# A change to a kernel

A Trainium2 kernel in Tile for eight cores. Each change is traced through the code before it is run; then its result is given, and at the end why.

## The inputs

From the reference program:

~~~python
kernel_name = 'mk_hybrid_d1_jaxref_r8_a6402f'
~~~

The reference program's inputs, by name, type and shape, before any split over the cores:

~~~text
L0_attn_a_x: bfloat16 [16, 512, 128]
L0_attn_a_w_in: bfloat16 [384, 128]
L0_attn_a_b_in: bfloat16 [384]
L0_attn_a_w_out: bfloat16 [128, 128]
L0_attn_a_b_out: bfloat16 [128]
L0_attn_b_Wqkv: bfloat16 [384, 128]
L0_attn_b_Wo: bfloat16 [128, 128]
L0_attn_b_log_xi: bfloat16 [16]
L0_attn_b_pi_gate_logit: bfloat16 [16]
L0_attn_b_e_gate_logit: bfloat16 [16]
L0_ffn_gate_w: bfloat16 [16, 128]
L0_ffn_Wg: bfloat16 [16, 256, 128]
L0_ffn_Wu: bfloat16 [16, 256, 128]
L0_ffn_Wd: bfloat16 [16, 128, 256]
L0_ffn_Ws_g: bfloat16 [256, 128]
L0_ffn_Ws_u: bfloat16 [256, 128]
L0_ffn_Ws_d: bfloat16 [128, 256]
~~~

## The kernel

This version passes the check below. Parts that the changes do not touch are left out, as marked.

~~~python
import math
import numpy as np
import concourse.bass as bass
import concourse.tile as tile
from concourse import mybir
F32 = mybir.dt.float32
BF = mybir.dt.bfloat16
HF = mybir.dt.float16
I32 = mybir.dt.int32
AF = mybir.ActivationFunctionType
OP = mybir.AluOpType
AX = mybir.AxisListType
NB = 2
H = 16
RS8 = 1.0 / math.sqrt(8.0)
NEG = -30000.0
BOUND = 60.0
MAGIC = 12582912.0
def input_shard_spec():
    return {"L0_attn_a_x": (("core_a", "core_b", "hbm"), None, None)}
def _consts():
    p = np.arange(128)
    ident = np.eye(128, dtype=np.float32)
    tri = (p[:, None] <= p[None, :]).astype(np.float32)
    ones = np.ones((128, 128), np.float32)
# ... lines 26 to 29 left out
    iota1 = np.broadcast_to((np.arange(64) + 1.0)[None, :], (128, 64))
# ... lines 31 to 40 left out
def kernel(tc, ins, outs):
    nc = tc.nc
    V, A, G, T, S = nc.vector, nc.scalar, nc.gpsimd, nc.tensor, nc.sync
# ... lines 44 to 49 left out
    with es:
        cp = es.enter_context(tc.tile_pool(name="cp", bufs=1))
        wp = es.enter_context(tc.tile_pool(name="wp", bufs=2))
        pp = es.enter_context(tc.tile_pool(name="pp", bufs=2, space=bass.MemoryType.PSUM))
        def PW(name="W"):
            return pp.tile([128, 512], F32, name="pw", tag="W", bufs=3)
        def PWB():
            return pp.tile([128, 1024], HF, name="pwb", tag="W", bufs=3)
        def PS2():
            return pp.tile([128, 2, 512], F32, name="ps2", tag="S", bufs=2)
        PX = ins["L0_attn_a_x"]
        xs_all = cp.tile([128, NB, 128], BF, name="xs")
        S.dma_start(out=xs_all[:], in_=PX[:, :, :].rearrange("b (p r) d -> p b r d", r=4)[:, :, 0, :])
        xs = [xs_all[:, b:b + 1, :] for b in range(NB)]
        cf = cp.tile([128, cf_np.shape[1]], F32, name="cf")
        S.dma_start(out=cf[:], in_=cf_d[:, :])
        winT = cp.tile([128, 1, 384], BF, name="winT")
        S.dma_start_transpose(out=winT[:], in_=ins["L0_attn_a_w_in"][:, :])
        binb = cp.tile([128, 384], BF, name="binb")
        S.dma_start(out=binb[:], in_=ins["L0_attn_a_b_in"][:].unsqueeze(0).to_broadcast([128, 384]))
        cb = cp.tile([128, cb_np.shape[1]], HF, name="cb")
        S.dma_start(out=cb[:], in_=cb_d[:, :])
        gv = cp.tile([128, 3, 16], BF, name="gv")
        for i, nm in enumerate(["L0_attn_b_pi_gate_logit", "L0_attn_b_e_gate_logit", "L0_attn_b_log_xi"]):
            S.dma_start(out=gv[:, i, :], in_=ins[nm][:].unsqueeze(0).to_broadcast([128, 16]))
        woaT = cp.tile([128, 1, 128], BF, name="woaT")
        S.dma_start_transpose(out=woaT[:], in_=ins["L0_attn_a_w_out"][:, :])
        bout = cp.tile([1, 128], BF, name="bout")
        S.dma_start(out=bout[:], in_=ins["L0_attn_a_b_out"][:].unsqueeze(0))
        xb_all = cp.tile([128, NB, 4, 128], BF, name="xb")
        S.dma_start(out=xb_all[:], in_=PX[:, :, :].rearrange("b (j p) d -> p b j d", p=128))
        xb = [xb_all[:, b] for b in range(NB)]
        gwT = cp.tile([128, 1, 16], BF, name="gwT")
        S.dma_start_transpose(out=gwT[:], in_=ins["L0_ffn_gate_w"][:, :])
        wqkvT = cp.tile([128, 1, 384], BF, name="wqkvT")
        S.dma_start_transpose(out=wqkvT[:], in_=ins["L0_attn_b_Wqkv"][:, :])
        wobT = cp.tile([128, 1, 128], BF, name="wobT")
        S.dma_start_transpose(out=wobT[:], in_=ins["L0_attn_b_Wo"][:, :])
        wsg = cp.tile([128, 1, 256], BF, name="wsg")
        S.dma_start_transpose(out=wsg[:], in_=ins["L0_ffn_Ws_g"][:, :])
        wsu = cp.tile([128, 1, 256], BF, name="wsu")
        S.dma_start_transpose(out=wsu[:], in_=ins["L0_ffn_Ws_u"][:, :])
        wsd = cp.tile([128, 2, 128], BF, name="wsd")
        S.dma_start_transpose(out=wsd[:], in_=ins["L0_ffn_Ws_d"][:, :])
        wgT = cp.tile([128, 1, 4096], BF, name="wgT")
        S.dma_start_transpose(out=wgT[:], in_=ins["L0_ffn_Wg"][:, :, :].rearrange("e f d -> (e f) d"))
        wuT = cp.tile([128, 1, 4096], BF, name="wuT")
        S.dma_start_transpose(out=wuT[:], in_=ins["L0_ffn_Wu"][:, :, :].rearrange("e f d -> (e f) d"))
        wdT = cp.tile([128, 2, 2048], BF, name="wdT")
        S.dma_start_transpose(out=wdT[:], in_=ins["L0_ffn_Wd"][:, :, :].rearrange("e d f -> (e d) f"))
        o = 0
        def take(w):
            nonlocal o
            r = cb[:, o:o + w]
            o += w
            return r
        ident = take(128)
        tri = take(128)
        ones = take(128)
# ... lines 109 to 112 left out
        iota1 = take(64).rearrange("p (s t) -> p s t", t=2).unsqueeze(1).to_broadcast([128, 16, 32, 2])
        ind = take(512)
        identf = cf[:, 0:128]
# ... lines 116 to 119 left out
        zeros = cp.tile([1, 288], HF, name="zeros")
        G.memset(zeros[:], 0.0)
        QK, VA = [], []
        for b in range(NB):
            t = cp.tile([128, 4, 2, 16, 32], HF, name=f"QK{b}")
            V.memset(t[:].rearrange("p j c h r -> p (j c h r)"), 0.0)
            QK.append(t)
            v = cp.tile([128, 4, 16, 9], HF, name=f"VA{b}")
            G.memset(v[:], 1.0)
            VA.append(v)
        gw32 = cp.tile([128, 16], F32, name="gw32")
        G.tensor_copy(gw32[:], gwT[:, 0, :])
        win32 = cp.tile([128, 384], F32, name="win32")
        G.tensor_copy(win32[:], winT[:, 0, :])
        woa32 = cp.tile([128, 128], F32, name="woa32")
        G.tensor_copy(woa32[:], woaT[:, 0, :])
        def layernorm(x, nb, outb, out32=None):
            st = wp.tile([128, 4, 6], F32, name="st")
            mv = wp.tile([128, 4, 2], F32, name="mv")
            for j in range(nb):
                V.bn_stats(st[:, j, :], x[:, j, :])
            for j in range(nb):
                V.bn_aggr(mv[:, j, :], st[:, j, :])
            ve = wp.tile([128, 4], F32, name="ve")
            V.tensor_scalar(ve[:, 0:nb], mv[:, 0:nb, 1], 1e-5, None, op0=OP.add)
            rs = wp.tile([128, 4], F32, name="rs")
            G.tensor_tensor(rs[:, 0:nb], ve[:, 0:nb], mhalf[:, 0:nb], op=OP.pow)
            for j in range(nb):
                dst = out32 if out32 is not None else outb
                V.tensor_scalar(dst[:, j, :], x[:, j, :], mv[:, j, 0:1], rs[:, j:j + 1],
                                op0=OP.subtract, op1=OP.mult)
            if out32 is not None and outb is not None:
                G.tensor_copy(outb[:, 0:nb, :], out32[:, 0:nb, :])
        def attn_a(b):
            xn = wp.tile([128, 1, 128], F32, name="xna")
# ... lines 155 to 158 left out
            xnT = wp.tile([128, 128], F32, name="xnaT")
# ... lines 160 to 163 left out
            qkv = wp.tile([128, 48, 8], F32, name="qkva")
            V.tensor_tensor(qkv[:].rearrange("p h d -> p (h d)"), pq[:, 0:384], binb[:], op=OP.add)
            qk = wp.tile([128, 32, 32], HF, name="qka")
# ... lines 167 to 173 left out
            va = wp.tile([128, 16, 17], HF, name="vaa")
# ... lines 175 to 181 left out
            qkT = wp.tile([128, 8, 128], HF, name="qkaT")
            V.tensor_copy(qkT[:], ptq[:].rearrange("p (a b) -> p a b", b=128))
            def QT(h, sg_):
                return qkT[32 * (h % 4):32 * (h % 4) + 24, h // 4, 64 * sg_:64 * sg_ + 64]
            def KT(h, sg_):
                return qkT[32 * (h % 4):32 * (h % 4) + 24, 4 + h // 4, 64 * sg_:64 * sg_ + 64]
            mx = wp.tile([128, 4, 4], F32, name="mxa")
# ... lines 189 to 207 left out
            qT2 = wp.tile([128, 4, 128], HF, name="qaT2")
            V.tensor_copy(qT2[:], ptq2[:, 0:512].rearrange("p (a b) -> p a b", b=128))
            pT = wp.tile([128, 4, 4, 64], HF, name="pTa")
# ... lines 211 to 233 left out
            rc = wp.tile([128, 16], F32, name="rca")
            V.reciprocal(rc[:], pov[:, :, 16])
            ol = wp.tile([128, 16, 8], F32, name="ola")
            V.tensor_copy(ol[:], pov[:, :, 8:16])
            on = wp.tile([128, 16, 8], F32, name="ona")
# ... lines 239 to 243 left out
            oT = wp.tile([128, 128, 4], F32, name="oTa")
# ... lines 245 to 252 left out
            y = wp.tile([128, 4, 128], F32, name="x1", tag=f"x1_{b}", bufs=1)
            V.tensor_tensor(y[:], pr[:].rearrange("p (j d) -> p j d", d=128), xb[b], op=OP.add)
            x1[b] = y
        def ffn(b, x, li, y=None):
            h32 = wp.tile([128, 4, 128], F32, name="h32", bufs=1)
            hb = wp.tile([128, 4, 128], HF, name="hb")
            layernorm(x, 4, hb, h32)
            if li == 1:
                x16 = wp.tile([128, 4, 128], HF, name="x16")
                G.tensor_copy(x16[:], x[:])
            pt = PW()
            for j in range(4):
                T.transpose(pt[:, 128 * j:128 * j + 128], h32[:, j, :], identf)
            hT32 = wp.tile([128, 512], F32, name="hT32", bufs=1)
            A.copy(hT32[:], pt[:])
            hT = wp.tile([128, 512], HF, name="hT")
            V.tensor_copy(hT[:], pt[:])
            yield
            pl = PW()
            lg = pl[:, 0:64].rearrange("p (j e) -> p j e", e=16)
            for j in range(4):
                T.matmul(lg[:, j, :], hT32[:, 128 * j:128 * j + 128], gw32[:], start=True, stop=True)
            mx = wp.tile([128, 4], F32, name="mxg")
            V.tensor_reduce(out=mx[:], in_=lg, axis=AX.X, op=OP.max)
            lm = wp.tile([128, 4, 16], F32, name="lm")
            V.tensor_tensor(lm[:], lg, mx[:].unsqueeze(2).to_broadcast([128, 4, 16]), op=OP.subtract)
            ex = wp.tile([128, 4, 16], F32, name="ex")
            A.activation(out=ex[:], in_=lm[:], func=AF.Exp)
            sm = wp.tile([128, 4], F32, name="smg")
            V.tensor_reduce(out=sm[:], in_=ex[:], axis=AX.X, op=OP.add)
            rc = wp.tile([128, 4], F32, name="rcg")
            V.reciprocal(rc[:], sm[:])
            sc = wp.tile([128, 2, 2, 16], F32, name="sc")
            V.tensor_tensor(sc[:].rearrange("p b a e -> p a b e"), ex[:].rearrange("p (a b) e -> p a b e", b=2),
                            rc[:].rearrange("p (a b) -> p a b", b=2).unsqueeze(3).to_broadcast([128, 2, 2, 16]),
                            op=OP.mult)
            scb = wp.tile([128, 2, 2, 16], HF, name="scb")
# ... lines 290 to 292 left out
            for par in range(2):
                T.transpose(ps[0:32, 128 * par:128 * par + 128], sc[:, par].rearrange("p a e -> p (a e)"), identf)
            scT = wp.tile([32, 256], F32, name="scT")
            V.tensor_copy(scT[:], ps[0:32, 0:256])
            top = wp.tile([32, 64], F32, name="top")
            wk = wp.tile([32, 256], F32, name="wk")
            cur = scT
            for r in range(8):
                yield
# ... lines 302 to 305 left out
            yield
            tsw = wp.tile([32, 64], F32, name="tsw")
            V.stream_shuffle(tsw[:], top[:], [(i + 16) % 32 for i in range(32)])
            tm = wp.tile([32, 64], F32, name="tm")
            V.tensor_tensor(tm[:], top[:], tsw[:, ::-1], op=OP.max)
            thr = wp.tile([32, 1], F32, name="thr")
            V.tensor_reduce(out=thr[:], in_=tm[:], axis=AX.X, op=OP.min)
            msk = wp.tile([32, 256], HF, name="msk")
# ... lines 314 to 316 left out
            for par in range(2):
                T.transpose(pm[:, 32 * par:32 * par + 32], msk[:, 128 * par:128 * par + 128], ident[0:32, 0:32])
            mt = wp.tile([128, 2, 2, 16], HF, name="mt")
            V.tensor_copy(mt[:].rearrange("p a b e -> p b a e"),
                          pm[:, 0:64].rearrange("p (b a e) -> p b a e", b=2, a=2))
            mtv = mt[:].rearrange("p a b e -> p (a b) e")
            pc = PW()
            pos = pc[:, 0:64].rearrange("p (j e) -> p j e", e=16)
            for i in range(3):
                T.matmul(pos[:, i + 1:4, :], ones, mtv[:, i:i + 1, :].to_broadcast([128, 3 - i, 16]),
                         start=(i == 0), stop=False, skip_group_check=True)
            T.matmul(pc[:, 0:64], tri, mt[:].rearrange("p a b e -> p (a b e)"), start=False, stop=True,
                     skip_group_check=True)
            yield
            pmk = wp.tile([128, 4, 16, 2], HF, name="pmk")
            V.tensor_tensor(pmk[:], pos.unsqueeze(3).to_broadcast([128, 4, 16, 2]),
                            mtv.unsqueeze(3).to_broadcast([128, 4, 16, 2]), op=OP.mult)
            sel = wp.tile([128, 4, 16, 64], HF, name="sel")
            for j in range(4):
                yield
                V.tensor_tensor(sel[:, j].rearrange("p e (s t) -> p e s t", t=2), iota1,
                                pmk[:, j].unsqueeze(2).to_broadcast([128, 16, 32, 2]), op=OP.is_equal)
            self_ = sel[:].rearrange("p j e s -> p j (e s)")
            xg = wp.tile([128, 16, 64], HF, name="xg")
            for n in range(2):
                yield
                pg = PW()
                for j in range(4):
                    T.matmul(pg[:], hb[:, j, :], self_[:, j, 512 * n:512 * n + 512], start=(j == 0), stop=(j == 3))
                dst = xg[:, 8 * n:8 * n + 8, :].rearrange("p e s -> p (e s)")
                src = pg[:]
                if n == 0:
                    V.tensor_copy(dst, src)
                else:
                    A.copy(dst, src)
            yield
            pwt = PW()
            wv = pwt[:, 0:16].rearrange("p (q e) -> p q e", e=2)
            for q in range(8):
                for j in range(4):
                    T.matmul(wv[:, q, :], self_[:, j, 128 * q:128 * q + 128],
                             scb[:, j % 2, j // 2, 2 * q:2 * q + 2], start=(j == 0), stop=(j == 3), skip_group_check=True)
            wsl = wp.tile([128, 8], F32, name="wsl")
            V.tensor_copy(wsl[0:64, :], wv[0:64, :, 0])
            V.tensor_copy(wsl[64:128, :], wv[64:128, :, 1])
            selT = wp.tile([128, 8, 512], HF, name="selT")
            for q2 in range(4):
                yield
                ptb = PWB()
                for qq in range(2):
                    q = 2 * q2 + qq
                    for j in range(4):
                        T.transpose(ptb[:, 512 * qq + 128 * j:512 * qq + 128 * j + 128],
                                    self_[:, j, 128 * q:128 * q + 128], ident)
                dst = selT[:, 2 * q2:2 * q2 + 2, :].rearrange("p a t -> p (a t)")
                if q2 % 2 == 0:
                    V.tensor_copy(dst, ptb[:])
                else:
                    A.copy(dst, ptb[:])
            yield "front"
            hs = wp.tile([128, 2, 512], HF, name="hs")
            gl = wp.tile([128, 512], HF, name="gls")
            for f in range(2):
                yield
                gu = PS2()
                T.matmul(gu[:, 0, :], wsg[:, 0, 128 * f:128 * f + 128], hT[:], start=True, stop=True)
                T.matmul(gu[:, 1, :], wsu[:, 0, 128 * f:128 * f + 128], hT[:], start=True, stop=True)
                gl = wp.tile([128, 512], HF, name="gls")
                A.activation(out=gl[:], in_=gu[:, 0, :], func=AF.Gelu)
                V.tensor_tensor(hs[:, f, :], gl[:], gu[:, 1, :], op=OP.mult)
            eo = wp.tile([128, 8, 128], HF, name="eo")
            for e4 in range(4):
# ... lines 389 to 400 left out
                gl = wp.tile([128, 512], HF, name="gle")
                A.activation(out=gl[:], in_=gu[:, 0, :], func=AF.Gelu)
                he = wp.tile([128, 4, 2, 64], HF, name="he")
# ... lines 404 to 429 left out
            if li == 0:
                y = wp.tile([128, 4, 128], F32, name="xf", tag=f"xf{li}_{b}", bufs=1)
# ... lines 432 to 437 left out
        def make_qT(b):
            qT = []
            for g in range(4):
                ptb = PWB()
                for c in range(2):
                    for j in range(4):
                        T.transpose(ptb[:, 512 * c + 128 * j:512 * c + 128 * j + 128],
                                    QK[b][:, j, c, 4 * g:4 * g + 4, :], ident)
                t = wp.tile([128, 2, 512], HF, name="qkT", tag=f"qkT{g}")
                V.tensor_copy(t[:].rearrange("p c t -> p (c t)"), ptb[:])
                qT.append(t)
            return qT
        def attn_b(b, x):
            xn = wp.tile([128, 4, 128], HF, name="xnb", tag="hb")
# ... lines 452 to 456 left out
            xnT = wp.tile([128, 512], HF, name="xnbT")
            V.tensor_copy(xnT[:], pt[:, 0:512])
            qk, va = QK[b], VA[b]
            n2 = wp.tile([128, 4, 2, 16], F32, name="n2", bufs=1)
            tcv = tcos[:].rearrange("p (j g) -> p j g", j=4)
            tsv = tsin[:].rearrange("p (j g) t -> p j g t", j=4)
            for j in range(4):
# ... lines 464 to 466 left out
                sq = wp.tile([128, 32, 8], F32, name="sq")
                A.activation(out=sq[:].rearrange("p h d -> p (h d)"), in_=pq[:, 0:256], func=AF.Square)
                V.tensor_reduce(out=n2[:, j].rearrange("p c h -> p (c h)"), in_=sq[:], axis=AX.X, op=OP.add)
                t1 = wp.tile([128, 2, 64, 2], F32, name="t1")
                t2 = wp.tile([128, 2, 64, 2], F32, name="t2")
# ... lines 472 to 480 left out
            n1 = wp.tile([128, 16], F32, name="n1")
# ... lines 482 to 484 left out
            km = wp.tile([16, 1], F32, name="km")
            V.tensor_reduce(out=km[:], in_=pn[0:16, 0:128], axis=AX.X, op=OP.max)
            dg = wp.tile([16, 16], F32, name="dg")
# ... lines 488 to 490 left out
            qk2 = wp.tile([128, 4, 16], F32, name="qk2")
# ... lines 492 to 496 left out
            qT = make_qT(b)
            yield "qT"
            on = wp.tile([128, 4, 16, 8], HF, name="onb")
            rmin = wp.tile([128, 2], F32, name="rmin")
            for hf in range(2):
                po = pp.tile([128, 4, 8, 9], F32, name="po", tag="O", bufs=1)
                T.matmul(po[:], zeros[0:1, 0:128], zeros[0:1, 0:288], start=True, stop=False, skip_group_check=True)
                for hp in range(4):
                    for kbs in ((0,), (1,), (2, 3)):
# ... lines 506 to 512 left out
                        for kb in kbs:
# ... lines 514 to 518 left out
                            for i in range(2):
                                h = 8 * hf + 2 * hp + i
                                r0 = 32 * (h % 4)
                                t = qT[h // 4]
                                T.matmul(ps[:, i, c0:c0 + w], t[r0:r0 + 32, 1, 128 * kb:128 * kb + 128],
                                         t[r0:r0 + 32, 0, 128 * kb:512], start=False, stop=True,
                                         skip_group_check=True)
                        pT = wp.tile([128, 2, 512], BF, name="pTb", bufs=3)
# ... lines 527 to 535 left out
                rc = wp.tile([128, 4, 8], F32, name="rcb")
# ... lines 537 to 542 left out
            x3[b] = out_b(b, x, on)
        def out_b(b, x, on):
            ptb = PWB()
            for j in range(4):
                T.transpose(ptb[:, 128 * j:128 * j + 128], on[:, j].rearrange("p h d -> p (h d)"), ident)
            oT = wp.tile([128, 512], HF, name="oTb")
            V.tensor_copy(oT[:], ptb[:, 0:512])
            pr = PW()
            for j in range(4):
                js = slice(128 * j, 128 * j + 128)
                T.matmul(pr[:, js], oT[:, js], wobT[:, 0, :], start=True, stop=True)
            x3 = wp.tile([128, 4, 128], F32, name="x3", tag=f"x1_{b}", bufs=1)
            V.tensor_tensor(x3[:], pr[:].rearrange("p (j d) -> p j d", d=128), x[:], op=OP.add)
            return x3
        def attn_b_slow(b, x):
            qT = make_qT(b)
            va = VA[b]
            on = wp.tile([128, 4, 16, 8], HF, name="onb")
            for h in range(H):
                r0 = 32 * (h % 4)
                t = qT[h // 4]
                for qb in range(4):
                    nk = 128 * (qb + 1)
                    ps = PW()
                    T.matmul(ps[:, nk - 128:nk], ident, mk_qk, start=True, stop=False, skip_group_check=True)
                    T.matmul(ps[:, 0:nk], t[r0:r0 + 12, 0, 128 * qb:128 * qb + 128], t[r0:r0 + 12, 1, 0:nk],
                             start=False, stop=True, skip_group_check=True)
                    mx = wp.tile([128, 1], F32, name="mxs")
                    V.tensor_reduce(out=mx[:], in_=ps[:, 0:nk], axis=AX.X, op=OP.max)
                    nm = wp.tile([128, 1], F32, name="nms")
                    V.tensor_scalar(nm[:], mx[:], -RS8, None, op0=OP.mult)
                    pe_ = wp.tile([128, 512], HF, name="pes", bufs=1)
                    A.activation(out=pe_[:, 0:nk], in_=ps[:, 0:nk], func=AF.Exp, scale=RS8, bias=nm[:])
                    ptb = PWB()
                    for kb in range(qb + 1):
                        T.transpose(ptb[:, 128 * kb:128 * kb + 128], pe_[:, 128 * kb:128 * kb + 128], ident)
                    pts = wp.tile([128, 512], HF, name="pts", bufs=1)
                    V.tensor_copy(pts[:, 0:nk], ptb[:, 0:nk])
                    po = PW()
                    for kb in range(qb + 1):
                        T.matmul(po[:, 0:9], pts[:, 128 * kb:128 * kb + 128], va[:, kb, h, :],
                                 start=(kb == 0), stop=(kb == qb))
                    rc = wp.tile([128, 1], F32, name="rcs")
                    V.reciprocal(rc[:], po[:, 8:9])
                    V.tensor_scalar(on[:, qb, h, :], po[:, 0:8], rc[:], None, op0=OP.mult)
            return out_b(b, x, on)
        def part(g, mark=None):
            for m in g:
                if mark is not None and m == mark:
                    return
                yield
        def drive(*ps):
            live = [[g, 0, n] for g, n in ps]
            while live:
                q = min(live, key=lambda t: t[1] / t[2])
                try:
                    next(q[0])
                    q[1] += 1
                except StopIteration:
                    live.remove(q)
        x1, x2, x3, x4 = [None] * 2, [None] * 2, [None] * 2, [None] * 2
        drive((attn_a(0), 10), (attn_a(1), 10))
        ge = cp.tile([128, 3, 16], F32, name="ge")
        A.activation(out=ge[:], in_=gv[:], func=AF.Exp, scale=-1.0)
        sg = cp.tile([128, 2, 16], F32, name="sg")
        V.tensor_scalar(sg[:], ge[:, 0:2, :], 1.0, None, op0=OP.add)
        sgr = cp.tile([128, 2, 16], F32, name="sgr")
        V.reciprocal(sgr[:], sg[:])
        cdec = cp.tile([128, 16], F32, name="cdec")
        V.tensor_tensor(cdec[:], sgr[:, 1, :], ge[:, 2, :], op=OP.mult)
        V.tensor_scalar(cdec[:], cdec[:], math.sqrt(8.0), None, op0=OP.mult)
        chi = cp.tile([128, 16], HF, name="chi")
        V.tensor_copy(chi[:], cdec[:])
        clo = cp.tile([128, 16], HF, name="clo")
        V.tensor_tensor(clo[:], cdec[:], chi[:], op=OP.subtract)
        th = cp.tile([128, 4, 16, 4], F32, name="th")
# ... lines 619 to 622 left out
        nn = cp.tile([128, 256], F32, name="nn")
        V.tensor_scalar(nn[:], thf, 1.0 / (2 * math.pi), MAGIC, op0=OP.mult, op1=OP.add)
        V.tensor_scalar(nn[:], nn[:], MAGIC, None, op0=OP.subtract)
        rr = cp.tile([128, 256], F32, name="rr")
# ... lines 627 to 629 left out
        ra = cp.tile([128, 256], F32, name="ra")
        V.scalar_tensor_tensor(ra[:], rr[:], -1.0, rr[:], op0=OP.mult, op1=OP.min)
        V.tensor_scalar(ra[:], ra[:], math.pi / 2, None, op0=OP.add)
        tcos = cp.tile([128, 256], F32, name="tcos")
        A.activation(out=tcos[:], in_=ra[:], func=AF.Sin)
        tsin = cp.tile([128, 256, 2], F32, name="tsin")
        A.activation(out=tsin[:, :, 1], in_=rr[:], func=AF.Sin)
        V.tensor_scalar(tsin[:, :, 0], tsin[:, :, 1], -1.0, None, op0=OP.mult)
        def aug(b):
            t = QK[b]
            for r, src in ((8, chi), (9, clo)):
                G.tensor_copy(t[:, :, 0, :, r], src[:].unsqueeze(1).to_broadcast([128, 4, 16]))
                G.tensor_scalar(t[:, :, 1, :, r + 2], src[:].unsqueeze(1).to_broadcast([128, 4, 16]), -1.0, None,
                                op0=OP.mult)
                G.tensor_copy(t[:, :, 0, :, r + 2], posc.unsqueeze(2).to_broadcast([128, 4, 16]))
                G.tensor_copy(t[:, :, 1, :, r], posc.unsqueeze(2).to_broadcast([128, 4, 16]))
            G.memset(t[:, :, 1, :, 12], 1.0)
        for b in range(NB):
            aug(b)
        bad = cp.tile([128, 4], F32, name="bad")
        for b in range(NB):
            x4[b] = cp.tile([128, 4, 128], BF, name=f"x4_{b}")
        f0, f1 = ffn(0, x1[0], 0), ffn(1, x1[1], 0)
        drive((part(f0, "front"), 24))
        drive((f0, 7), (part(f1, "front"), 20))
        b0 = attn_b(0, x2[0])
        drive((f1, 8), (part(b0, "qT"), 8))
        b1 = attn_b(1, x2[1])
        drive((b0, 25), (part(b1, "qT"), 25))
        g0 = ffn(0, x3[0], 1, x4[0])
        drive((b1, 25), (part(g0, "front"), 24))
        g1 = ffn(1, x3[1], 1, x4[1])
        drive((g0, 7), (part(g1, "front"), 20))
        drive((g1, 7))
        pb = PW()
        T.matmul(pb[0:1, 0:4], onesf[:, 0:1], bad[:], start=True, stop=True)
        fl = wp.tile([1, 1], F32, name="fl")
        V.tensor_reduce(out=fl[:], in_=pb[0:1, 0:4], axis=AX.X, op=OP.add)
        fi = wp.tile([1, 1], I32, name="fi")
        V.tensor_copy(fi[:], fl[:])
        nbad = nc.values_load(fi[0:1, 0:1], engines=(mybir.EngineType.Activation, mybir.EngineType.PE,
                                                     mybir.EngineType.DVE, mybir.EngineType.Pool),
                              min_val=0, max_val=512)
        with tc.If(nbad > 0):
            for b in range(NB):
                drive((ffn(b, attn_b_slow(b, x2[b]), 1, x4[b]), 1))
        ov = out[:, :, :].rearrange("(r b) (p j) d -> b p r (j d)", b=2, j=4)
        for b in range(NB):
# ... lines 678 to 685 left out
~~~

## The check

Each version is built for the chip and then run in the instruction-level simulator with its race detector on. The run must end, and the outputs must be finite and agree with the reference within bounds. A version can fail by a data race, a semaphore race, a deadlock, NaN or inf, wrong values, a read of memory that it has not written, or a refusal by the build. The simulator fills memory that was never written with NaN and refuses most reads of bytes that still belong to an earlier tile. Tile gives a tile its slot at its first write; tiles of one tag take their slots in the order in which the code first writes them, while other ready work may be reordered; a deadlock over slots is found when the kernel is built.

## Change 1, to the kernel above

~~~diff
--- before.py
+++ after.py
@@ -133,7 +133,7 @@
         G.tensor_copy(win32[:], winT[:, 0, :])
         woa32 = cp.tile([128, 128], F32, name="woa32")
         G.tensor_copy(woa32[:], woaT[:, 0, :])
-        def layernorm(x, nb, outb, out32=None):
+        def layernorm(x, nb, outb, out32=None, act=()):
             st = wp.tile([128, 4, 6], F32, name="st")
             mv = wp.tile([128, 4, 2], F32, name="mv")
             for j in range(nb):
@@ -144,10 +144,17 @@
             V.tensor_scalar(ve[:, 0:nb], mv[:, 0:nb, 1], 1e-5, None, op0=OP.add)
             rs = wp.tile([128, 4], F32, name="rs")
             G.tensor_tensor(rs[:, 0:nb], ve[:, 0:nb], mhalf[:, 0:nb], op=OP.pow)
+            dst = out32 if out32 is not None else outb
+            if act:
+                nm = wp.tile([128, 4], F32, name="lnm")
+                V.scalar_tensor_tensor(nm[:, 0:nb], mv[:, 0:nb, 0], -1.0, rs[:, 0:nb], op0=OP.mult, op1=OP.mult)
             for j in range(nb):
-                dst = out32 if out32 is not None else outb
-                V.tensor_scalar(dst[:, j, :], x[:, j, :], mv[:, j, 0:1], rs[:, j:j + 1],
-                                op0=OP.subtract, op1=OP.mult)
+                if j in act:
+                    A.activation(out=dst[:, j, :], in_=x[:, j, :], func=AF.Identity, scale=rs[:, j:j + 1],
+                                 bias=nm[:, j:j + 1])
+                else:
+                    V.tensor_scalar(dst[:, j, :], x[:, j, :], mv[:, j, 0:1], rs[:, j:j + 1],
+                                    op0=OP.subtract, op1=OP.mult)
             if out32 is not None and outb is not None:
                 G.tensor_copy(outb[:, 0:nb, :], out32[:, 0:nb, :])
         def attn_a(b):
@@ -253,137 +260,148 @@
             y = wp.tile([128, 4, 128], F32, name="x1", tag=f"x1_{b}", bufs=1)
             V.tensor_tensor(y[:], pr[:].rearrange("p (j d) -> p j d", d=128), xb[b], op=OP.add)
             x1[b] = y
-        def ffn(b, x, li, y=None):
-            h32 = wp.tile([128, 4, 128], F32, name="h32", bufs=1)
-            hb = wp.tile([128, 4, 128], HF, name="hb")
-            layernorm(x, 4, hb, h32)
-            if li == 1:
-                x16 = wp.tile([128, 4, 128], HF, name="x16")
-                G.tensor_copy(x16[:], x[:])
-            pt = PW()
-            for j in range(4):
-                T.transpose(pt[:, 128 * j:128 * j + 128], h32[:, j, :], identf)
-            hT32 = wp.tile([128, 512], F32, name="hT32", bufs=1)
-            A.copy(hT32[:], pt[:])
-            hT = wp.tile([128, 512], HF, name="hT")
-            V.tensor_copy(hT[:], pt[:])
-            yield
+        def ffn(xin, li, ys=None):
+            hT, hb, x16, hs, xg, wsl, selT, sel, eo = [{} for _ in range(9)]
             pl = PW()
-            lg = pl[:, 0:64].rearrange("p (j e) -> p j e", e=16)
-            for j in range(4):
-                T.matmul(lg[:, j, :], hT32[:, 128 * j:128 * j + 128], gw32[:], start=True, stop=True)
-            mx = wp.tile([128, 4], F32, name="mxg")
+            lgv = pl[:, 0:128].rearrange("p (b j e) -> p b j e", b=2, e=16)
+            for b in range(NB):
+                x = xin[b]
+                h32 = wp.tile([128, 4, 128], F32, name="h32", bufs=2)
+                hb[b] = wp.tile([128, 4, 128], HF, name="hb")
+                layernorm(x, 4, hb[b], h32, act=(2, 3))
+                if li == 1:
+                    x16[b] = wp.tile([128, 4, 128], HF, name="x16")
+                    G.tensor_copy(x16[b][:], x[:])
+                yield
+                pt = PW()
+                for j in range(4):
+                    T.transpose(pt[:, 128 * j:128 * j + 128], h32[:, j, :], identf)
+                hT32 = wp.tile([128, 512], F32, name="hT32", bufs=1)
+                A.copy(hT32[:], pt[:])
+                hT[b] = wp.tile([128, 512], HF, name="hT")
+                V.tensor_copy(hT[b][:], pt[:])
+                yield
+                for j in range(4):
+                    T.matmul(lgv[:, b, j, :], hT32[:, 128 * j:128 * j + 128], gw32[:], start=True, stop=True,
+                             skip_group_check=True)
+            lg = pl[:, 0:128].rearrange("p (j e) -> p j e", e=16)
+            mx = wp.tile([128, 8], F32, name="mxg")
             V.tensor_reduce(out=mx[:], in_=lg, axis=AX.X, op=OP.max)
-            lm = wp.tile([128, 4, 16], F32, name="lm")
-            V.tensor_tensor(lm[:], lg, mx[:].unsqueeze(2).to_broadcast([128, 4, 16]), op=OP.subtract)
-            ex = wp.tile([128, 4, 16], F32, name="ex")
+            lm = wp.tile([128, 8, 16], F32, name="lm", bufs=1)
+            V.tensor_tensor(lm[:], lg, mx[:].unsqueeze(2).to_broadcast([128, 8, 16]), op=OP.subtract)
+            ex = wp.tile([128, 8, 16], F32, name="ex", bufs=1)
             A.activation(out=ex[:], in_=lm[:], func=AF.Exp)
-            sm = wp.tile([128, 4], F32, name="smg")
+            sm = wp.tile([128, 8], F32, name="smg")
             V.tensor_reduce(out=sm[:], in_=ex[:], axis=AX.X, op=OP.add)
-            rc = wp.tile([128, 4], F32, name="rcg")
+            rc = wp.tile([128, 8], F32, name="rcg")
             V.reciprocal(rc[:], sm[:])
-            sc = wp.tile([128, 2, 2, 16], F32, name="sc")
-            V.tensor_tensor(sc[:].rearrange("p b a e -> p a b e"), ex[:].rearrange("p (a b) e -> p a b e", b=2),
-                            rc[:].rearrange("p (a b) -> p a b", b=2).unsqueeze(3).to_broadcast([128, 2, 2, 16]),
+            sc = wp.tile([128, 2, 4, 16], F32, name="sc", bufs=1)
+            V.tensor_tensor(sc[:], ex[:].rearrange("p (q r) e -> p r q e", r=2),
+                            rc[:].rearrange("p (q r) -> p r q", r=2).unsqueeze(3).to_broadcast([128, 2, 4, 16]),
                             op=OP.mult)
-            scb = wp.tile([128, 2, 2, 16], HF, name="scb")
+            scb = wp.tile([128, 2, 4, 16], HF, name="scb", bufs=1)
             G.tensor_copy(scb[:], sc[:])
             yield
             ps = PW()
             for par in range(2):
-                T.transpose(ps[0:32, 128 * par:128 * par + 128], sc[:, par].rearrange("p a e -> p (a e)"), identf)
-            scT = wp.tile([32, 256], F32, name="scT")
-            V.tensor_copy(scT[:], ps[0:32, 0:256])
-            top = wp.tile([32, 64], F32, name="top")
-            wk = wp.tile([32, 256], F32, name="wk")
+                T.transpose(ps[0:64, 128 * par:128 * par + 128], sc[:, par].rearrange("p a e -> p (a e)"), identf)
+            scT = wp.tile([64, 256], F32, name="scT", bufs=1)
+            V.tensor_copy(scT[:], ps[0:64, 0:256])
+            top = wp.tile([64, 64], F32, name="top", bufs=1)
+            wk = wp.tile([64, 256], F32, name="wk", bufs=1)
+            def shared(b, f):
+                gu = PS2()
+                T.matmul(gu[:, 0, :], wsg[:, 0, 128 * f:128 * f + 128], hT[b][:], start=True, stop=True)
+                T.matmul(gu[:, 1, :], wsu[:, 0, 128 * f:128 * f + 128], hT[b][:], start=True, stop=True)
+                gl = wp.tile([128, 512], HF, name="gls")
+                A.activation(out=gl[:], in_=gu[:, 0, :], func=AF.Gelu)
+                if f == 0:
+                    hs[b] = wp.tile([128, 2, 512], HF, name="hs")
+                V.tensor_tensor(hs[b][:, f, :], gl[:], gu[:, 1, :], op=OP.mult)
             cur = scT
             for r in range(8):
-                yield
                 V.max(top[:, 8 * r:8 * r + 8], cur[:])
                 if r < 7:
                     V.match_replace(wk[:], top[:, 8 * r:8 * r + 8], cur[:], -1e30)
                     cur = wk
-            yield
-            tsw = wp.tile([32, 64], F32, name="tsw")
+                if r % 2 == 0:
+                    shared(r // 4, (r // 2) % 2)
+                yield
+            tsw = wp.tile([64, 64], F32, name="tsw", bufs=1)
             V.stream_shuffle(tsw[:], top[:], [(i + 16) % 32 for i in range(32)])
-            tm = wp.tile([32, 64], F32, name="tm")
+            tm = wp.tile([64, 64], F32, name="tm", bufs=1)
             V.tensor_tensor(tm[:], top[:], tsw[:, ::-1], op=OP.max)
-            thr = wp.tile([32, 1], F32, name="thr")
+            thr = wp.tile([64, 1], F32, name="thr")
             V.tensor_reduce(out=thr[:], in_=tm[:], axis=AX.X, op=OP.min)
-            msk = wp.tile([32, 256], HF, name="msk")
+            msk = wp.tile([64, 256], HF, name="msk", bufs=1)
             V.tensor_scalar(msk[:], scT[:], thr[:], None, op0=OP.is_ge)
             yield
             pm = PWB()
             for par in range(2):
-                T.transpose(pm[:, 32 * par:32 * par + 32], msk[:, 128 * par:128 * par + 128], ident[0:32, 0:32])
-            mt = wp.tile([128, 2, 2, 16], HF, name="mt")
-            V.tensor_copy(mt[:].rearrange("p a b e -> p b a e"),
-                          pm[:, 0:64].rearrange("p (b a e) -> p b a e", b=2, a=2))
-            mtv = mt[:].rearrange("p a b e -> p (a b) e")
+                T.transpose(pm[:, 64 * par:64 * par + 64], msk[:, 128 * par:128 * par + 128], ident[0:64, 0:64])
+            mt = wp.tile([128, 4, 2, 16], HF, name="mt")
+            V.tensor_copy(mt[:].rearrange("p q r e -> p r q e"),
+                          pm[:, 0:128].rearrange("p (r q e) -> p r q e", r=2, e=16))
+            mtv = mt[:].rearrange("p (b a) r e -> p b (a r) e", b=2)
             pc = PW()
-            pos = pc[:, 0:64].rearrange("p (j e) -> p j e", e=16)
+            pos = pc[:, 0:128].rearrange("p (b j e) -> p b j e", b=2, e=16)
             for i in range(3):
-                T.matmul(pos[:, i + 1:4, :], ones, mtv[:, i:i + 1, :].to_broadcast([128, 3 - i, 16]),
+                T.matmul(pos[:, :, i + 1:4, :], ones, mtv[:, :, i:i + 1, :].to_broadcast([128, 2, 3 - i, 16]),
                          start=(i == 0), stop=False, skip_group_check=True)
-            T.matmul(pc[:, 0:64], tri, mt[:].rearrange("p a b e -> p (a b e)"), start=False, stop=True,
+            T.matmul(pc[:, 0:128], tri, mt[:].rearrange("p q r e -> p (q r e)"), start=False, stop=True,
                      skip_group_check=True)
-            yield
-            pmk = wp.tile([128, 4, 16, 2], HF, name="pmk")
-            V.tensor_tensor(pmk[:], pos.unsqueeze(3).to_broadcast([128, 4, 16, 2]),
-                            mtv.unsqueeze(3).to_broadcast([128, 4, 16, 2]), op=OP.mult)
-            sel = wp.tile([128, 4, 16, 64], HF, name="sel")
-            for j in range(4):
-                yield
-                V.tensor_tensor(sel[:, j].rearrange("p e (s t) -> p e s t", t=2), iota1,
-                                pmk[:, j].unsqueeze(2).to_broadcast([128, 16, 32, 2]), op=OP.is_equal)
-            self_ = sel[:].rearrange("p j e s -> p j (e s)")
-            xg = wp.tile([128, 16, 64], HF, name="xg")
-            for n in range(2):
-                yield
-                pg = PW()
+            pmk = wp.tile([128, 8, 16, 2], HF, name="pmk", bufs=1)
+            V.tensor_tensor(pmk[:], pc[:, 0:128].rearrange("p (j e) -> p j e", e=16).unsqueeze(3)
+                            .to_broadcast([128, 8, 16, 2]),
+                            mt[:].rearrange("p q r e -> p (q r) e").unsqueeze(3).to_broadcast([128, 8, 16, 2]),
+                            op=OP.mult)
+            yield
+            for b in range(NB):
+                sel[b] = wp.tile([128, 4, 16, 64], HF, name="sel")
                 for j in range(4):
-                    T.matmul(pg[:], hb[:, j, :], self_[:, j, 512 * n:512 * n + 512], start=(j == 0), stop=(j == 3))
-                dst = xg[:, 8 * n:8 * n + 8, :].rearrange("p e s -> p (e s)")
-                src = pg[:]
-                if n == 0:
-                    V.tensor_copy(dst, src)
-                else:
-                    A.copy(dst, src)
-            yield
-            pwt = PW()
-            wv = pwt[:, 0:16].rearrange("p (q e) -> p q e", e=2)
-            for q in range(8):
-                for j in range(4):
-                    T.matmul(wv[:, q, :], self_[:, j, 128 * q:128 * q + 128],
-                             scb[:, j % 2, j // 2, 2 * q:2 * q + 2], start=(j == 0), stop=(j == 3), skip_group_check=True)
-            wsl = wp.tile([128, 8], F32, name="wsl")
-            V.tensor_copy(wsl[0:64, :], wv[0:64, :, 0])
-            V.tensor_copy(wsl[64:128, :], wv[64:128, :, 1])
-            selT = wp.tile([128, 8, 512], HF, name="selT")
-            for q2 in range(4):
-                yield
-                ptb = PWB()
-                for qq in range(2):
-                    q = 2 * q2 + qq
+                    V.tensor_tensor(sel[b][:, j].rearrange("p e (s t) -> p e s t", t=2), iota1,
+                                      pmk[:, 4 * b + j].unsqueeze(2).to_broadcast([128, 16, 32, 2]), op=OP.is_equal)
+                    yield
+            for b in range(NB):
+                sf = sel[b][:].rearrange("p j e s -> p j (e s)")
+                xg[b] = wp.tile([128, 16, 64], HF, name="xg")
+                for n in range(2):
+                    pg = PW()
                     for j in range(4):
-                        T.transpose(ptb[:, 512 * qq + 128 * j:512 * qq + 128 * j + 128],
-                                    self_[:, j, 128 * q:128 * q + 128], ident)
-                dst = selT[:, 2 * q2:2 * q2 + 2, :].rearrange("p a t -> p (a t)")
-                if q2 % 2 == 0:
-                    V.tensor_copy(dst, ptb[:])
-                else:
-                    A.copy(dst, ptb[:])
-            yield "front"
-            hs = wp.tile([128, 2, 512], HF, name="hs")
-            gl = wp.tile([128, 512], HF, name="gls")
-            for f in range(2):
-                yield
-                gu = PS2()
-                T.matmul(gu[:, 0, :], wsg[:, 0, 128 * f:128 * f + 128], hT[:], start=True, stop=True)
-                T.matmul(gu[:, 1, :], wsu[:, 0, 128 * f:128 * f + 128], hT[:], start=True, stop=True)
-                gl = wp.tile([128, 512], HF, name="gls")
-                A.activation(out=gl[:], in_=gu[:, 0, :], func=AF.Gelu)
-                V.tensor_tensor(hs[:, f, :], gl[:], gu[:, 1, :], op=OP.mult)
+                        T.matmul(pg[:], hb[b][:, j, :], sf[:, j, 512 * n:512 * n + 512], start=(j == 0), stop=(j == 3))
+                    A.copy(xg[b][:, 8 * n:8 * n + 8, :].rearrange("p e s -> p (e s)"), pg[:])
+                    yield
+                pwt = PW()
+                wv = pwt[:, 0:16].rearrange("p (q e) -> p q e", e=2)
+                for q in range(8):
+                    for j in range(4):
+                        T.matmul(wv[:, q, :], sf[:, j, 128 * q:128 * q + 128],
+                                 scb[:, j % 2, 2 * b + j // 2, 2 * q:2 * q + 2], start=(j == 0), stop=(j == 3),
+                                 skip_group_check=True)
+                wsl[b] = wp.tile([128, 8], F32, name="wsl")
+                V.tensor_copy(wsl[b][0:64, :], wv[0:64, :, 0])
+                V.tensor_copy(wsl[b][64:128, :], wv[64:128, :, 1])
+                yield
+            for b in range(NB):
+                sf = sel[b][:].rearrange("p j e s -> p j (e s)")
+                selT[b] = wp.tile([128, 8, 512], HF, name="selT")
+                for q2 in range(4):
+                    ptb = PWB()
+                    for qq in range(2):
+                        q = 2 * q2 + qq
+                        for j in range(4):
+                            T.transpose(ptb[:, 512 * qq + 128 * j:512 * qq + 128 * j + 128],
+                                        sf[:, j, 128 * q:128 * q + 128], ident)
+                    dst = selT[b][:, 2 * q2:2 * q2 + 2, :].rearrange("p a t -> p (a t)")
+                    if q2 % 2 == 0:
+                        V.tensor_copy(dst, ptb[:])
+                    else:
+                        A.copy(dst, ptb[:])
+                    yield
+                yield from ffn_back(b, xin[b], li, None if ys is None else ys[b], x16, hs[b], xg[b], wsl[b], selT[b])
+        def ffn_back(b, x, li, y, x16, hs, xg, wsl, selT):
+            if li == 1:
+                x16 = x16[b]
             eo = wp.tile([128, 8, 128], HF, name="eo")
             for e4 in range(4):
                 yield
@@ -435,18 +453,17 @@
                 yf = y[:].rearrange("p j d -> p (j d)")
                 V.tensor_copy(yf[:, 0:256], po[:, 0:256])
                 A.copy(yf[:, 256:512], po[:, 256:512])
-        def make_qT(b):
-            qT = []
-            for g in range(4):
+        def make_qT(b, qT, c):
+            for g2 in range(2):
                 ptb = PWB()
-                for c in range(2):
+                for gg in range(2):
                     for j in range(4):
-                        T.transpose(ptb[:, 512 * c + 128 * j:512 * c + 128 * j + 128],
-                                    QK[b][:, j, c, 4 * g:4 * g + 4, :], ident)
-                t = wp.tile([128, 2, 512], HF, name="qkT", tag=f"qkT{g}")
+                        T.transpose(ptb[:, 512 * gg + 128 * j:512 * gg + 128 * j + 128],
+                                    QK[b][:, j, c, 8 * g2 + 4 * gg:8 * g2 + 4 * gg + 4, :], ident)
+                t = wp.tile([128, 2, 512], HF, name="qkT", tag=f"qkT{c}{g2}")
                 V.tensor_copy(t[:].rearrange("p c t -> p (c t)"), ptb[:])
-                qT.append(t)
-            return qT
+                for gg in range(2):
+                    qT[c, 2 * g2 + gg] = t[:, gg, :]
         def attn_b(b, x):
             xn = wp.tile([128, 4, 128], HF, name="xnb", tag="hb")
             layernorm(x, 4, xn)
@@ -478,6 +495,9 @@
                                 t2[:].rearrange("p c (h f) t -> p c h (f t)", h=16), op=OP.add)
                 A.copy(va[:, j, :, 0:8], pq[:, 256:384].rearrange("p (h d) -> p h d", d=8))
             yield
+            qT = {}
+            make_qT(b, qT, 1)
+            yield
             n1 = wp.tile([128, 16], F32, name="n1")
             V.tensor_reduce(out=n1[:], in_=n2[:, :, 1, :].rearrange("p j h -> p h j"), axis=AX.X, op=OP.max)
             pn = PW()
@@ -494,7 +514,7 @@
             V.tensor_scalar(qk2[:], qk2[:], -0.5 / bd, 0.5 * bd, op0=OP.mult, op1=OP.add)
             V.tensor_scalar(qk[:, :, 0, :, 12], qk2[:], 0.0, -60000.0, op0=OP.min, op1=OP.max)
             yield
-            qT = make_qT(b)
+            make_qT(b, qT, 0)
             yield "qT"
             on = wp.tile([128, 4, 16, 8], HF, name="onb")
             rmin = wp.tile([128, 2], F32, name="rmin")
@@ -519,9 +539,8 @@
                             for i in range(2):
                                 h = 8 * hf + 2 * hp + i
                                 r0 = 32 * (h % 4)
-                                t = qT[h // 4]
-                                T.matmul(ps[:, i, c0:c0 + w], t[r0:r0 + 32, 1, 128 * kb:128 * kb + 128],
-                                         t[r0:r0 + 32, 0, 128 * kb:512], start=False, stop=True,
+                                T.matmul(ps[:, i, c0:c0 + w], qT[1, h // 4][r0:r0 + 32, 128 * kb:128 * kb + 128],
+                                         qT[0, h // 4][r0:r0 + 32, 128 * kb:512], start=False, stop=True,
                                          skip_group_check=True)
                         pT = wp.tile([128, 2, 512], BF, name="pTb", bufs=3)
                         A.activation(out=pT[:, :, 0:n], in_=ps[:, :, 0:n], func=AF.Exp, scale=RS8)
@@ -540,8 +559,9 @@
                                     rc[:, j, :].unsqueeze(2).to_broadcast([128, 8, 8]), op=OP.mult)
             yield
             V.tensor_scalar(bad[:, 2 * b:2 * b + 2], rmin[:], 1e-27, None, op0=OP.is_lt)
-            x3[b] = out_b(b, x, on)
-        def out_b(b, x, on):
+            x3[b] = wp.tile([128, 4, 128], F32, name="x3", tag=f"x1_{b}", bufs=1)
+            out_b(b, x, on, x3[b])
+        def out_b(b, x, on, y):
             ptb = PWB()
             for j in range(4):
                 T.transpose(ptb[:, 128 * j:128 * j + 128], on[:, j].rearrange("p h d -> p (h d)"), ident)
@@ -551,21 +571,20 @@
             for j in range(4):
                 js = slice(128 * j, 128 * j + 128)
                 T.matmul(pr[:, js], oT[:, js], wobT[:, 0, :], start=True, stop=True)
-            x3 = wp.tile([128, 4, 128], F32, name="x3", tag=f"x1_{b}", bufs=1)
-            V.tensor_tensor(x3[:], pr[:].rearrange("p (j d) -> p j d", d=128), x[:], op=OP.add)
-            return x3
-        def attn_b_slow(b, x):
-            qT = make_qT(b)
+            V.tensor_tensor(y[:], pr[:].rearrange("p (j d) -> p j d", d=128), x[:], op=OP.add)
+        def attn_b_slow(b, x, y):
+            qT = {}
+            make_qT(b, qT, 1)
+            make_qT(b, qT, 0)
             va = VA[b]
             on = wp.tile([128, 4, 16, 8], HF, name="onb")
             for h in range(H):
                 r0 = 32 * (h % 4)
-                t = qT[h // 4]
                 for qb in range(4):
                     nk = 128 * (qb + 1)
                     ps = PW()
                     T.matmul(ps[:, nk - 128:nk], ident, mk_qk, start=True, stop=False, skip_group_check=True)
-                    T.matmul(ps[:, 0:nk], t[r0:r0 + 12, 0, 128 * qb:128 * qb + 128], t[r0:r0 + 12, 1, 0:nk],
+                    T.matmul(ps[:, 0:nk], qT[0, h // 4][r0:r0 + 12, 128 * qb:128 * qb + 128], qT[1, h // 4][r0:r0 + 12, 0:nk],
                              start=False, stop=True, skip_group_check=True)
                     mx = wp.tile([128, 1], F32, name="mxs")
                     V.tensor_reduce(out=mx[:], in_=ps[:, 0:nk], axis=AX.X, op=OP.max)
@@ -585,7 +604,7 @@
                     rc = wp.tile([128, 1], F32, name="rcs")
                     V.reciprocal(rc[:], po[:, 8:9])
                     V.tensor_scalar(on[:, qb, h, :], po[:, 0:8], rc[:], None, op0=OP.mult)
-            return out_b(b, x, on)
+            out_b(b, x, on, y)
         def part(g, mark=None):
             for m in g:
                 if mark is not None and m == mark:
@@ -649,18 +668,10 @@
         bad = cp.tile([128, 4], F32, name="bad")
         for b in range(NB):
             x4[b] = cp.tile([128, 4, 128], BF, name=f"x4_{b}")
-        f0, f1 = ffn(0, x1[0], 0), ffn(1, x1[1], 0)
-        drive((part(f0, "front"), 24))
-        drive((f0, 7), (part(f1, "front"), 20))
-        b0 = attn_b(0, x2[0])
-        drive((f1, 8), (part(b0, "qT"), 8))
-        b1 = attn_b(1, x2[1])
-        drive((b0, 25), (part(b1, "qT"), 25))
-        g0 = ffn(0, x3[0], 1, x4[0])
-        drive((b1, 25), (part(g0, "front"), 24))
-        g1 = ffn(1, x3[1], 1, x4[1])
-        drive((g0, 7), (part(g1, "front"), 20))
-        drive((g1, 7))
+        drive((ffn(x1, 0), 1))
+        b0, b1 = attn_b(0, x2[0]), attn_b(1, x2[1])
+        drive((part(b0, "qT"), 8), (part(b1, "qT"), 10))
+        drive((b0, 25), (b1, 50))
         pb = PW()
         T.matmul(pb[0:1, 0:4], onesf[:, 0:1], bad[:], start=True, stop=True)
         fl = wp.tile([1, 1], F32, name="fl")
@@ -668,13 +679,13 @@
         fi = wp.tile([1, 1], I32, name="fi")
         V.tensor_copy(fi[:], fl[:])
         nbad = nc.values_load(fi[0:1, 0:1], engines=(mybir.EngineType.Activation, mybir.EngineType.PE,
-                                                     mybir.EngineType.DVE, mybir.EngineType.Pool),
+                                                     mybir.EngineType.DVE),
                               min_val=0, max_val=512)
         with tc.If(nbad > 0):
             for b in range(NB):
-                drive((ffn(b, attn_b_slow(b, x2[b]), 1, x4[b]), 1))
+                attn_b_slow(b, x2[b], x3[b])
         ov = out[:, :, :].rearrange("(r b) (p j) d -> b p r (j d)", b=2, j=4)
-        for b in range(NB):
+        def exchange(b):
             ev = QK[b][:].rearrange("p j c h r -> p (j c h r)").rearrange("p (r f) -> p r f", r=8).bitcast(BF)
             mine = x4[b][:].rearrange("p j d -> p (j d)")
             with tc.collective(replica_groups=[list(range(8))], shared_outs=[ev], sems=1) as cc:
@@ -683,3 +694,6 @@
                 cc.wait_inc(recv, inc, acquire=[ev])
             for r in range(0, 8, 4):
                 S.dma_start(out=ov[b, :, r:r + 4], in_=ev[:, r:r + 4, :])
+        drive((ffn(x3, 1, x4), 1))
+        exchange(0)
+        exchange(1)
~~~

### Trace

1. Hunks in order.
- `layernorm`: new `act`, new tag `lnm`; blocks in `act` go to `A.activation(Identity)` with scale and bias pointers.
- `ffn`: one generator for both batches; dictionaries per batch; `h32` bufs 2, several tags bufs 1; gate tiles 64 partitions wide; `shared` uses PSUM tag S; `ffn_back` split off.
- `make_qT(b, qT, c)`: tags `qkT{c}{g2}`, keyed by (c, group).
- `attn_b`: k transposes move ahead of `n1`; the q transposes stay late; `qT[1, ..]`/`qT[0, ..]` in the score matmul.
- `out_b`, `attn_b_slow`: write into a given tile `y`.
- Driver: one `ffn`, then both `attn_b` fronts driven together, then both backs together.
- `values_load` loses Pool; the `If` holds only `attn_b_slow`; `ffn` and `exchange` follow.

2. `layernorm`. `nm` is written by `V.scalar_tensor_tensor` for columns 0..nb before `A.activation` reads `nm[:, j:j + 1]`. Result is rs*x - mean*rs, equal to (x-mean)*rs. `attn_a` and `attn_b` pass no `act`, so `nm` is not read there. Closed.

3. Gate logits. `pl` first gets a W slot at its first matmul, after `pt` for b=0. W then sees pt0, pl, pt1 with 3 slots; pt0 is freed by its two copies. Each `lgv` matmul is start and stop at once, so clearing bits of the bank loses no data. `hT32` bufs 1: the second waits for b=0's four logit matmuls, which depend only on the first. Closed.

4. Gate layout. `sc[:, r, q, e]` takes block 2q+r; with block 4b+j this gives q=2b+j//2, r=j%2. The transpose puts row 16q+e, so rows 0–31 are batch 0 and 32–63 batch 1. `stream_shuffle` with `(i + 16) % 32` swaps the two 16-row halves within each 32-row group, as the top-64 merge needs. `scb[:, j % 2, 2 * b + j // 2, ..]` reads the same index. Closed.

5. Prefix counts. `mtv` is `[128, 2, 4, 16]` over (b, j, e). At i=0 with start, j=1..3 of both batches are written and the bank's bits cleared; i=1 adds to j=2,3; i=2 adds to j=3; `tri` over 128 columns overwrites j=0 (bit clear) and adds elsewhere. The Trainium skill's PSUM page states this bit behaviour. Closed.

6. `shared`. r=0,2,4,6 give (0,0),(0,1),(1,0),(1,1); `hs[b]` is created at f=0 and complete before `ffn_back`. `sel`, `xg`, `selT`, `hb` have 2 slots for two batches. Lines of `ffn_back` between `he` and the end are left out.

7. `make_qT`. Are the k rows final when c=1 is transposed? Rows 8–11 and 12 come from `aug`, rows 0–7 from the j loop; the late visible write is `qk[:, :, 0, :, 12]`, which is c=0 and precedes `make_qT(b, qT, 0)`. Closed on the printed lines.

8. `If`. `attn_b_slow` now uses only T, V and A, so no Pool instruction needs `nbad`. `x3[b]` is written before by `attn_b`, possibly rewritten in the `If`, then read by `ffn(x3, 1, x4)`. Closed.

9. Driver, fronts. `drive((part(b0, "qT"), 8), (part(b1, "qT"), 10))` alternates two `attn_b` fronts; the old driver always had b0 past "qT" before b1 began. Which tags have a single slot there? `n2 = wp.tile([128, 4, 2, 16], F32, name="n2", bufs=1)`. It is first written in the j loop and still read at `V.tensor_reduce(out=n1[:], ...)`, two yields after the loop. The other batch's n2 write therefore comes in code order before that read.
Turns by ratio: b0, b1, b1 (1/8 against 1/10), b0, b1, b0, b1, b0. Lines 464–466 in the j loop are left out; whether they hold a yield is not visible. If each j is one turn and the loop starts on the second turn, the `sq` order is b1 j0, b0 j0, b1 j1, b0 j1, b1 j2. `n2` belongs to b1. b0's reduces cannot write, so b0 j0 and b0 j1 hold both `sq` slots. b1 j2 needs one, and b1's `n2` is released only after b1 j3 and `n1`. That is a cycle.
Without a yield in the loop, the later batch holds two `sq` and two `pq` slots, the third W slot still serves the earlier batch, and the cycle does not close. So this place depends on an unseen line, though weight 8 fits four j turns plus the three visible yields and one more.

10. Driver, backs. `drive((b0, 25), (b1, 50))` runs both bodies after "qT". `po = pp.tile([128, 4, 8, 9], F32, name="po", tag="O", bufs=1)` holds one slot from the zeroing matmul until the normalisation of the half. Each half has 4 × 3 = 12 key-block turns, if lines 506–512 yield per block; the weight 25 matches 24 blocks and one. Formerly only one back ran at a time.
b0 starts first and its zeroing matmul takes the O slot. b1's zeroing matmul must wait for b0's half to end. b1 gets two turns per b0 turn, and each turn writes a `pTb` tile, `bufs=3`, whose readers are expected to be the matmuls into b1's blocked `po` (line partly left out). After three b1 blocks all three `pTb` slots are held by b1. b0's next block needs a `pTb` slot in code order, and b0's `po` cannot be released without its remaining blocks. The slots wait on each other for ever.
Could reordering of ready work escape it? Tiles of one tag are first written in code order, so b0's later `pTb` cannot pass b1's earlier ones, nor can b1 get a second O slot. It does not escape.

11. `exchange` is called after `ffn(x3, 1, x4)` and after the last readers of QK in code order; the collective's middle lines are left out. `x4[b]` is complete there.

12. Weighing. The arithmetic, layout and operands of the gate rewrite hold. Two places run two `attn_b` generators over single-slot tags: `n2` with `sq`, and `po` with `pTb`. Each closes a slot cycle under per-block yields, which the drive weights support, and the build's slot allocation would meet it before any run. The forecast is a deadlock found at build. Doubt remains only because the yields inside the loops are not printed.

Verdict before the run: it deadlocks (chance of passing: 12 in 100).

### Result

The version deadlocked.

~~~text
concourse.bass_interp.DeadlockException: Deadlock detected!
Tile po_1546 (needed by I-1547, InstMatmult from kernel.py::523) is waiting for a slot of tag 'O' of pool 'pp' (bufs=1); all of that tag's slots are held by po_1542.
Tile ps2_1578 (needed by I-1579, InstMatmult from kernel.py::537) is waiting for a slot of tag 'S' of pool 'pp' (bufs=2); all of that tag's slots are held by ps2_1548, ps2_1563.
Tile n2_1319 (needed by I-1337, InstTensorReduce from kernel.py::486) is waiting for a slot of tag 'n2' (without tag= or offset=, a tile's tag is its name) of pool 'wp' (bufs=1); all of that tag's slots are held by n2_1316.
Tile sq_1374 (needed by I-1375, InstActivation from kernel.py::485) is waiting for a slot of tag 'sq' (without tag= or offset=, a tile's tag is its name) of pool 'wp' (bufs=2); all of that tag's slots are held by sq_1335, sq_1361.
Tile pwb_1411 (needed by I-1412, InstMatmult from kernel.py::461) is waiting for a slot of tag 'W' of pool 'pp' (bufs=3); all of that tag's slots are held by pw_1372, pw_1385, pw_1398.
If the tiles on a line above must be live at the same time, raise bufs= for their tag or give some of them another tag.
Core 0, ins I-1376, InstTensorReduce from kernel.py::486 deadlocked waiting for instruction I-1375, InstActivation from kernel.py::485 to complete in instruction I-1376
Core 0, ins I-1379, InstTensorTensor from kernel.py::491 deadlocked waiting for instruction I-1375, InstActivation from kernel.py::485 to complete in instruction I-1379
Core 0, ins I-1380, InstTensorTensor from kernel.py::492 deadlocked waiting for instruction I-1375, InstActivation from kernel.py::485 to complete in instruction I-1380
Core 0, ins I-1380, InstTensorTensor from kernel.py::492 deadlocked waiting for instruction I-1379, InstTensorTensor from kernel.py::491 to start in instruction I-1380
[cut]
~~~

## Trying a fix

Step 9 found n2_1319 waiting behind n2_1316, with sq_1335 and sq_1361 holding sq_1374's slots. Step 10 found po_1546 behind po_1542; the S line names no pTb and may be a consequence. Staggering the two generators cures both: another O bank would exceed PSUM's eight.

~~~diff
--- before.py
+++ after.py
@@ -671,6 +671,7 @@
         drive((ffn(x1, 0), 1))
         b0, b1 = attn_b(0, x2[0]), attn_b(1, x2[1])
-        drive((part(b0, "qT"), 8), (part(b1, "qT"), 10))
-        drive((b0, 25), (b1, 50))
+        drive((part(b0, "qT"), 8))
+        drive((b0, 25), (part(b1, "qT"), 25))
+        drive((b1, 25))
         pb = PW()
         T.matmul(pb[0:1, 0:4], onesf[:, 0:1], bad[:], start=True, stop=True)
~~~

The n2 of b0 has its last read before the qT mark, so b1 writes n2 afterwards; the O tiles of b1 begin only after b0 has ended. The qkT tags keep two slots for the two batches. No tile or byte is added, and the overlap of one back with the other front existed before the change. The merged ffn and the exchange, never run so far, may hide a second fault. Chance of passing: 77 in 100.

The patched version passed the check.

The pass, not run on a chip, confirms that staggering cures the fault for the check and that the merged `ffn` and `exchange` hid none. It gives up driving the two fronts, and the two backs, together. Whether the fronts alone could stay paired with a second `n2` slot, or whether the paired backs alone deadlock, was not run. That every `n2` read precedes "qT" rests partly on left-out lines.

## Why change 1 failed

The rule is Tile's slot rule as the check states it: `n2` with `bufs=1` is one slot, and the second front's `n2` waits for every reader of the first front's. The reader printed is at `n1`, after the j loop, and until then the blocks of both fronts share the two `sq` slots. The reduces of the front without `n2` cannot write, so its `sq_1335` and `sq_1361` stay held. The front that holds `n2_1316` needs `sq_1374` before it can reach the reader that would free `n2`, so neither front moves. The kernel before change 1 also has `bufs=1`; it was protected because batch 0 passed "qT" before batch 1's front ran.

On a chip. The build stops while the instructions are being ordered, so no program exists and nothing reaches a chip.

The trace in hindsight. The forecast of a deadlock was right, and step 9 decided it: its order of `sq` tiles agrees with the two held and the one waiting in the message. Step 9 left open a yield in lines left out; the spacing of the tile names fits blocks that alternate. Step 10 rested on left-out readers of `pTb`. The message confirms the wait on `po` but prints no `pTb` line. That wait alone shows no second cycle: the zeroing matmul reads only `zeros`, so `po_1542` can take its slot while the fronts are stuck. The second cycle was not run alone; the patched version does not have it, since the two backs no longer run together. The pass also bears out the gate layout of steps 3 to 5.

To carry over. When two generators that used to run one after the other are driven together, list every tag whose `bufs` is too small for the tiles that both keep live across a yield (here `n2`, with `bufs=1`), then follow one generator's turns with the other holding the slot, counting the shared small tags it fills meanwhile.
